# A change to a kernel

A Trainium2 kernel in raw Bass. Each change is traced through the code before it is run; then its result is given, and at the end why.

## The inputs

From the reference program:

~~~python
kernel_name = 'mk_xattn_ffn_d1_seqx_r8_8507f4'
~~~

The reference program's inputs, by name, type and shape:

~~~text
x: float32 [128, 64, 128]
ctx_1024: float32 [128, 64, 128]
L0_xattn_ig_kernel: float32 [384, 4]
L0_xattn_ig_bias: float32 [4]
L0_xattn_fg_kernel: float32 [384, 4]
L0_xattn_fg_bias: float32 [4]
L0_xattn_outnorm_weight: float32 [4, 32]
L0_ffn_ln_gamma: float32 [128]
L0_ffn_ln_beta: float32 [128]
L0_ffn_abel_w: float32 [128, 128]
L0_ffn_abel_b: float32 [128]
L0_ffn_moe_gate_w: float32 [128, 8]
L0_ffn_moe_gate_b: float32 [8]
L0_ffn_ew1: float32 [8, 128, 256]
L0_ffn_eb1: float32 [8, 256]
L0_ffn_ew2: float32 [8, 256, 128]
L0_ffn_eb2: float32 [8, 128]
L0_ffn_gens: float32 [3, 128, 128]
L0_ffn_gc_w: float32 [256, 1]
L0_ffn_gc_b: float32 [1]
~~~

## The kernel

This version passes the check below. Parts that the changes do not touch are left out, as marked.

~~~python
from contextlib import ExitStack
import concourse.bass as bass
from concourse import mybir
F32 = mybir.dt.float32
F32R = mybir.dt.float32r
BF16 = mybir.dt.bfloat16
ALU = mybir.AluOpType
ACT = mybir.ActivationFunctionType
AX_X = mybir.AxisListType.X
P = 128
S = 64
D = 128
NH = 4
DH = D // NH
SEQ = 8
C = 4
T = C * P
E = 8
HID = 256
HF = HID // P
WT_COL = 512 - P
EL_ROWS = 2 * NH + 4
V1 = DH + 1
EPS_NORM = 1e-5
EPS_HEAD = 1e-6
EPS_DEN = 1e-6
QK_SCALE = DH ** -0.5
NEG = -1e30
HALVINGS = 7
DEGREE = 8
NROT = 3
VECTOR_QUERY, VECTOR_ATTEND, VECTOR_NORM, VECTOR_ROUTE, VECTOR_MIX = 4, 5, 14, 14, 1
POOL_ATTEND, POOL_NORM, POOL_MIX = 1, 1, 1
POOL_EYES, POOL_XBD, POOL_STEPS = 3, 4, 16
JOBS, BIAS_JOB = 9, 5
def job_of(e):
    return e + (e > 4)
def job_bank(par, job):
    return 2 + (JOBS * par + job) % 2
class Links:
    def __init__(self, eng, sem, per_tile, tile):
        self.eng, self.sem, self.per_tile, self.base, self.n = eng, sem, per_tile, tile * per_tile, 0
    def __call__(self, ins):
        self.n += 1
        ins.then_inc(self.sem, 1)
        self.eng.wait_ge(self.sem, self.base + self.n)
    def end(self):
        assert self.n == self.per_tile, (self.n, self.per_tile)
def after(eng, sem, value):
    if not isinstance(value, int) or value > 0:
        eng.wait_ge(sem, value)
def build(nc, x, ctx_in, ig_w, ig_b, fg_w, fg_b, onorm_w, ln_g, ln_b, abel_w, abel_b, mg_w, mg_b,
          ew1, eb1, ew2, eb2, gens, gc_w, gc_b, out):
    TILES = x.shape[0] // SEQ
# ... lines 55 to 57 left out
    with ExitStack() as stack:
        def sb(name, shape, dt=F32):
            return stack.enter_context(nc.sbuf_tensor(name, shape, dt))
        def sem(name):
            return stack.enter_context(nc.semaphore(name))
        pa = stack.enter_context(nc.psum_tensor("pa", [P, 4, 512], F32))
        pb = stack.enter_context(nc.psum_tensor("pb", [P, 4, 512], F32))
# ... lines 65 to 76 left out
        w2r = sb("w2r", [P, E * HF, D])
# ... lines 78 to 80 left out
        b2t = sb("b2t", [P, C, E])
        b2m = sb("b2m", [32, C])
        b2b = sb("b2b", [32, C, D])
        b2p = sb("b2p", [96, C, D], F32R)
# ... lines 85 to 102 left out
        rot = sb("rot", [P, 2, D])
# ... lines 104 to 119 left out
        gt = sb("gt", [P, 2 * NH, C])
        gT = sb("gT", [32, P])
# ... lines 122 to 199 left out
        s_setup_v = sem("s_setup_v")
        s_ready_v = sem("s_ready_v")
        s_gat_ps = sem("s_gat_ps")
        s_exp_ps = sem("s_exp_ps")
        s_exp_t = sem("s_exp_t")
        s_exp_u = sem("s_exp_u")
        s_rot_ps = sem("s_rot_ps")
        s_rot = sem("s_rot")
        s_w2_ps = sem("s_w2_ps")
        s_w2t = sem("s_w2t")
        s_w2r = sem("s_w2r")
        s_b1_ps = sem("s_b1_ps")
        s_b1 = sem("s_b1")
        s_b2b = sem("s_b2b")
        s_x = [sem("s_x0"), sem("s_x1")]
        s_c = [sem("s_c0"), sem("s_c1")]
        s_v_query = sem("s_v_query")
        s_v_attend = sem("s_v_attend")
        s_v_route = sem("s_v_route")
        s_v_norm = sem("s_v_norm")
        s_v_mix = sem("s_v_mix")
        s_g_attend = sem("s_g_attend")
        s_g_norm = sem("s_g_norm")
        s_g_mix = sem("s_g_mix")
# ... lines 224 to 234 left out
        s_gT_ps = sem("s_gT_ps")
        s_gT = sem("s_gT")
# ... lines 237 to 250 left out
        s_hm = sem("s_hm")
# ... lines 252 to 287 left out
        EXP_STEPS = DEGREE - 1 + HALVINGS
        N_EARLY = 16 * 12
        block = stack.enter_context(nc.Block())
        @block.sync
        def _(sp):
# ... lines 293 to 304 left out
            def gate_rows(u):
                sp.wait_ge(s_gT, u + 1)
                for j in range(2):
                    sp.dma_start(gr[:, j, :], gT[16 * j:16 * j + 16, :].rearrange("r (b t) -> r b t", b=2)
                                 ).then_inc(s_gr, 16)
            def decay_rows(u):
                sp.wait_ge(s_gs, u + 1)
                sp.dma_start(el[0:2 * NH].bitcast(F32), gs[:, :].bitcast(F32)).then_inc(s_erow, 16)
                for b in range(2):
                    sp.dma_start(er[2 * NH + b:EL_ROWS:2].bitcast(F32), ms[b::2, :].bitcast(F32)
                                 ).then_inc(s_erow, 16)
# ... lines 316 to 320 left out
            def bcast(row, n):
                return row.rearrange("(a n) -> a n", a=1).broadcast_to([P, n])
# ... lines 323 to 346 left out
            gate_rows(1)
            def body(t, par, stored=True):
                load(t + 2, par)
                decay_rows(t + 1)
                if stored:
                    store(t - 2, par)
                gate_rows(t + 2)
# ... lines 354 to 364 left out
        def _(pool):
# ... lines 366 to 409 left out
            def carry():
                g.tensor_tensor(carrier[:, :], mhalf[0:1, 0:1], mhalf[0:1, 0:1], ALU.mult)
            def query_rstd(u):
                pool.wait_ge(s_xvar, u + 1)
                g.tensor_tensor(rstd[:, :], var[:, :], mhalf[:, 0:C], ALU.pow).then_inc(s_xrstd, 1)
# ... lines 415 to 424 left out
            def head_rstd(u):
                pool.wait_ge(s_hvar, u + 1)
                g.tensor_tensor(hrs[:, :], hvar[:, :], mhalf[:, :], ALU.pow).then_inc(s_hrs, 1)
# ... lines 428 to 446 left out
            def gate_abel(t, par):
                after(pool, s_zz, t)
                pool.wait_ge(s_ab, t + 1)
                g.tensor_tensor(z1[:, :, :], ab[:, par], gc1[:, :].unsqueeze(1).broadcast_to([P, C, D]), ALU.mult)
# ... lines 451 to 455 left out
            def mix_terms(t, par):
                g.tensor_tensor(diff[:, :, :], acc[:, par], ab[:, par], ALU.subtract)
                g.tensor_tensor(bab2[:, :, :], base[:, par], ab[:, par], ALU.add).then_inc(s_db, 1)
            def body(t, par, attend=True, norm=True, experts=True, mix=True):
                other = 1 - par
                link_a = Links(pool, s_g_attend, POOL_ATTEND, t + 2)
                link_n = Links(pool, s_g_norm, POOL_NORM, t + 1)
                link_m = Links(pool, s_g_mix, POOL_MIX, t - 1)
                if attend:
                    query_rstd(t + 2)
                if mix:
                    gate_sum(t - 1, other, link_m)
                if norm:
                    head_rstd(t + 1)
                    residual(t + 1, other, link_n)
                if attend:
                    values_split(t + 2, par, link_a)
                if norm:
                    norm_rstd(t + 1)
                if mix:
                    mix_terms(t - 1, other)
                if norm:
                    base_sum(t + 1, other)
                if experts:
                    gate_abel(t, par)
                for stage, link in ((attend, link_a), (norm, link_n), (mix, link_m)):
                    if stage:
                        link.end()
# ... lines 484 to 507 left out
        def _(act):
            a = nc.scalar
            def gelu(t, e):
                for f in range(HF):
                    act.wait_ge(s_h_ps, 16 * t + 2 * e + f + 1)
                    if e >= 2:
                        act.wait_ge(s_y_ps, JOBS * t + job_of(e - 2) + 1)
                    else:
                        after(act, s_y_ps, JOBS * (t - 1) + job_of(e + 6) + 1)
                    a.activation(hT[:, e % 2, f, :], pb[:, f, :], ACT.Gelu, bias=b1[:, e, f:f + 1]).then_inc(s_h, 1)
            def gelu_abel(t, par):
                act.wait_ge(s_abp, t + 1)
                after(act, s_db, t - 1)
                a.activation(ab[:, par], abp[:, :, :], ACT.Gelu).then_inc(s_ab, 1)
            def query_t(u):
                act.wait_ge(s_xqT_ps, u + 1)
                after(act, s_g_ps, u)
                for q in range(2):
                    ins = a.activation(xqT[:, 256 * q:256 * q + 256].rearrange("d (g b s) -> d b g s", g=2, b=2),
                                       pa[:, 0, 256 * q:256 * q + 256].rearrange("d (b g s) -> d b g s", b=2, g=2),
                                       ACT.Copy)
                ins.then_inc(s_xqT, 1)
            def query_heads(u):
                act.wait_ge(s_xqT, u + 1)
                after(act, s_qk, 2 * u)
                for h in range(NH):
                    rows = slice(DH * h, DH * h + DH)
                    ins = a.activation(xbd[rows, :, h, :], pa[rows, 0, :].rearrange("d (b s) -> d b s", b=SEQ),
                                       ACT.Copy)
                ins.then_inc(s_xbd, 1)
            def head_squares(u):
                act.wait_ge(s_hc, u + 1)
                a.activation(hsq[:, :, :], hc[:, :, :], ACT.Square).then_inc(s_hsq, 1)
            def log_sigmoid(u):
                act.wait_ge(s_gr, 32 * u + 32)
                a.activation(fabs[:, :], gr[:, 1, :], ACT.Abs).then_inc(s_fabs, 1)
                act.wait_ge(s_fabs, u + 1)
                a.activation(fexp[:, :], fabs[:, :], ACT.Exp, scale=-1.0).then_inc(s_fexp, 1)
                act.wait_ge(s_fexp, u + 1)
                a.activation(fln[:, :], fexp[:, :], ACT.Ln, bias=1.0).then_inc(s_fln, 1)
            def decay(u):
                act.wait_ge(s_enm_ps, u + 1)
                a.activation(enm[:, :, :].rearrange("p q n -> p (q n)"), pa[:, 2, 0:16], ACT.Exp,
                             scale=-1.0).then_inc(s_enm, 1)
                for n, q in enumerate((1, 0)):
                    act.wait_ge(s_e, 2 * u + n + 1)
                    a.activation(dm[:, 2 * q:2 * q + 2, :].rearrange("p k n -> p (k n)"), pa[:, 2 + q, :],
                                 ACT.Exp).then_inc(s_d, 1)
            def norm_t(u, par):
                act.wait_ge(s_yT_ps, u + 1)
                a.activation(xn[:, par, :], pa[:, 0, :], ACT.Identity, bias=lnb[:, 0:1],
                             scale=lng[:, 0:1]).then_inc(s_xn, 1)
            def route(u):
                act.wait_ge(s_dl, u + 1)
                a.activation(th[:, :], dl[:, :], ACT.Tanh, scale=0.5).then_inc(s_th, 1)
            def mix_gate(t):
                act.wait_ge(s_zs, t + 1)
                a.activation(zt[:, :], zs[:, :], ACT.Tanh, bias=hgcb[:, 0:1], scale=0.5).then_inc(s_zt, 1)
            def exp_square(n):
                act.wait_ge(s_exp_ps, n + 1)
                a.activation(um[:, (n + 1) % 2, :, :].rearrange("p r n -> p (r n)"), pb[:, 1, 0:NROT * P],
                             ACT.Copy).then_inc(s_exp_u, 1)
            def body(t, par, attend=True, norm=True, mix=True, routed=True):
                gelu(t, 0)
                if attend:
                    query_t(t + 2)
                if routed:
                    route(t)
                gelu(t, 1)
                gelu(t, 2)
                if norm:
                    head_squares(t + 1)
                if attend:
                    query_heads(t + 2)
                gelu(t, 3)
                gelu(t, 4)
                if attend:
                    log_sigmoid(t + 2)
                gelu(t, 5)
                if mix:
                    mix_gate(t - 1)
                gelu_abel(t, par)
                gelu(t, 6)
                if attend:
                    decay(t + 2)
                gelu(t, 7)
                if norm:
                    norm_t(t + 1, 1 - par)
            def second_weights(bank, n, dest, done):
                act.wait_ge(s_w2_ps, n + 1)
                a.activation(dest[:, 4 * (n % 4):4 * (n % 4) + 4, :].rearrange("p r n -> p (r n)"), pb[:, bank, :],
                             ACT.Copy).then_inc(done, 1)
            query_t(0)
            act.wait_ge(s_pool, POOL_XBD)
            query_heads(0)
            log_sigmoid(0)
            second_weights(2, 0, w2t, s_w2t)
            second_weights(3, 1, w2t, s_w2t)
            decay(0)
            act.wait_ge(s_w1, 16)
            a.activation(w1h[:, :, :], w1f[:, :, :], ACT.Copy).then_inc(s_w1h, 1)
            query_t(1)
            head_squares(0)
            query_heads(1)
            exp_square(7)
            second_weights(2, 2, w2t, s_w2t)
            second_weights(3, 3, w2t, s_w2t)
            log_sigmoid(1)
            exp_square(8)
            exp_square(9)
            act.wait_ge(s_early, N_EARLY)
            norm_t(0, 0)
            exp_square(10)
            exp_square(11)
            decay(1)
            exp_square(12)
            route(0)
            exp_square(13)
            second_weights(2, 6, w2r, s_w2r)
            second_weights(3, 7, w2r, s_w2r)
            act.wait_ge(s_ready_v, 1)
            body(0, 0, mix=False, routed=False)
            body(1, 1)
            with act.Fori(1, TILES // 2 - 1) as i:
                body(2 * i, 0)
                body(2 * i + 1, 1)
            body(TILES - 2, 0, attend=False)
            body(TILES - 1, 1, attend=False, norm=False)
            mix_gate(TILES - 1)
        @block.vector
        def _(dve):
            v = nc.vector
            g3 = "p r n -> p (r n)"
            steps = 0
            def step(ins):
# ... lines 643 to 646 left out
            def exp_start():
                dve.wait_ge(s_gens, 16)
                dve.wait_ge(s_pool, POOL_EYES)
                dve.wait_ge(s_gat_ps, 1)
                v.tensor_scalar(gat[:, :, :].rearrange(g3), pb[:, 0, 0:NROT * P], 2.0 ** -HALVINGS, None, ALU.mult)
                step(v.tensor_scalar(ga[:, :, :], ga[:, :, :], 2.0 ** -HALVINGS, None, ALU.mult))
                v.scalar_tensor_tensor(out=tm[:, 0], in0=ga[:, :, :], scalar=1.0 / DEGREE, in1=eye3[:, :, :],
                                       op0=ALU.mult, op1=ALU.add).then_inc(s_exp_t, 1)
                v.scalar_tensor_tensor(out=um[:, 0], in0=gat[:, :, :], scalar=1.0 / DEGREE, in1=eye3[:, :, :],
                                       op0=ALU.mult, op1=ALU.add).then_inc(s_exp_u, 1)
            def exp_step(n):
                dve.wait_ge(s_exp_ps, n + 1)
                tn = tm[:, (n + 1) % 2, :, :].rearrange(g3)
                un = um[:, (n + 1) % 2, :, :].rearrange(g3)
                k = DEGREE - 1 - n
                if k > 0:
                    v.scalar_tensor_tensor(out=tn, in0=pb[:, 0, 0:NROT * P], scalar=1.0 / k,
                                           in1=eye3[:, :, :].rearrange(g3), op0=ALU.mult,
                                           op1=ALU.add).then_inc(s_exp_t, 1)
                    v.scalar_tensor_tensor(out=un, in0=pb[:, 1, 0:NROT * P], scalar=1.0 / k,
                                           in1=eye3[:, :, :].rearrange(g3), op0=ALU.mult,
                                           op1=ALU.add).then_inc(s_exp_u, 1)
                else:
                    v.tensor_copy(tn, pb[:, 0, 0:NROT * P]).then_inc(s_exp_t, 1)
            def exp_end():
                for n in range(2):
                    dve.wait_ge(s_rot_ps, n + 1)
                    v.tensor_copy(rot[:, n, :], pb[:, 2 + n, 0:D]).then_inc(s_rot, 1)
            def biases_transposed():
                dve.wait_ge(s_b1_ps, 1)
                v.tensor_copy(b1[:, :, :].rearrange("p e f -> p (e f)"), pb[:, 2, 0:E * HF])
                v.tensor_copy(b2t[:, :, :], pb[:, 2, E * HF:E * HF + E].unsqueeze(1).broadcast_to([P, C, E])
                              ).then_inc(s_b1, 1)
            def expert_weights_turned():
                for n in range(2):
                    dve.wait_ge(s_w2_ps, 4 + n + 1)
                    v.tensor_copy(w2r[:, 4 * n:4 * n + 4, :].rearrange(g3), pb[:, n, :])
                dve.wait_ge(s_b1_ps, 2)
                v.tensor_tensor(b2b[:, :, :], pa[0:32, 1, 0:D].unsqueeze(1).broadcast_to([32, C, D]),
                                b2m[:, :].unsqueeze(2).broadcast_to([32, C, D]), ALU.mult).then_inc(s_b2b, 1)
                dve.wait_ge(s_b2b, 1)
                v.tensor_copy(b2p[0:32, :, :], b2b[:, :, :]).then_inc(s_b2b, 1)
                v.tensor_copy(b2p[32:64, :, :], b2b[:, :, :])
                dve.wait_ge(s_b2b, 2)
                v.tensor_tensor(b2p[64:96, :, :], b2b[:, :, :], b2p[0:32, :, :].bitcast(F32), ALU.subtract
                                ).then_inc(s_ready_v, 1)
            def gate_weights():
                dve.wait_ge(s_gate_w, 64)
                v.tensor_copy(wgq[:, :].rearrange("d (j h) -> d j h", j=2), wgr[:, 0])
                v.tensor_tensor(wgc[:, :].rearrange("d (j h) -> d j h", j=2), wgr[:, 1], wgr[:, 2],
                                ALU.add).then_inc(s_gates_v, 1)
            def fixed_rows():
                dve.wait_ge(s_pool, POOL_STEPS)
                v.tensor_copy(el[:, :, :, :], elc[:, :, :, :])
                v.tensor_copy(er[:, :, :, :], erc[:, :, :, :])
# ... lines 702 to 713 left out
            def query_stats(u, par, link):
                dve.wait_ge(s_x[par], 8 * (u - par) + 16)
                statistics(xs[:, par], link)
                v.tensor_scalar(var[:, :], vr[:, :], EPS_NORM, None, ALU.add).then_inc(s_xvar, 1)
            def query_norm(u, par):
                dve.wait_ge(s_xrstd, u + 1)
                after(dve, s_xqT_ps, u)
                for c in range(C):
                    ins = v.tensor_scalar(xq[:, c, :], xs[:, par, c, :], mean[:, c:c + 1], rstd[:, c:c + 1],
                                          ALU.subtract, ALU.mult)
                ins.then_inc(s_xq, 1)
            def context_t(u):
                dve.wait_ge(s_cT_ps, u + 1)
                after(dve, s_qk, 2 * u)
                v.tensor_copy(cT[:, :], pa[:, 1, :]).then_inc(s_cT, 1)
            def gates_plus_bias(u):
                dve.wait_ge(s_g_ps, u + 1)
                v.tensor_tensor(gt[:, :, :], pa[:, 2, 0:32].rearrange("p (n k) -> p n k", k=C),
                                bg[:, :, :].rearrange("p j h -> p (j h)").unsqueeze(2).broadcast_to([P, 2 * NH, C]),
                                ALU.add).then_inc(s_gt, 1)
            def gates_out(u):
                dve.wait_ge(s_gT_ps, u + 1)
                v.tensor_copy(gT[:, :], pa[0:32, 2, P:2 * P]).then_inc(s_gT, 1)
            def decay_rows(u, link):
                dve.wait_ge(s_fln, u + 1)
                link(v.scalar_tensor_tensor(out=lf[:, :], in0=gr[:, 1, :], scalar=0.0, in1=fln[:, :],
                                            op0=ALU.min, op1=ALU.subtract))
                link(v.tensor_tensor_scan(cum[:, :], ones_row[:, :], lf[:, :], 0.0, ALU.mult, ALU.add))
                link(v.tensor_tensor(av[:, :], gr[:, 0, :], cum[:, :], ALU.subtract))
                link(v.tensor_tensor_scan(mx[:, :], av[:, :], av[:, :], -3.0e38, ALU.max, ALU.max))
                v.tensor_tensor(mld[:, :], cum[:, :], mx[:, :], ALU.add).then_inc(s_mld, 1)
                v.tensor_copy(gs[0:32, :], av[:, :])
                link(v.tensor_scalar(ms[0:32, :], mx[:, :], -1.0, None, ALU.mult))
                v.tensor_tensor(gs[32:64, :], av[:, :], gs[0:32, :].bitcast(F32), ALU.subtract)
                v.scalar_tensor_tensor(out=ms[32:64, :], in0=mx[:, :], scalar=-1.0, in1=ms[0:32, :].bitcast(F32),
                                       op0=ALU.mult, op1=ALU.subtract).then_inc(s_gs, 1)
            def decayed(u):
                after(dve, s_pv, u)
                for n, q in enumerate((1, 0)):
                    dve.wait_ge(s_qk, 2 * u + n + 1)
# ... lines 754 to 758 left out
            def heads(u, link):
                dve.wait_ge(s_pv, u + 1)
                dve.wait_ge(s_enm, u + 1)
                hu = pa[:, 2:4, 0:2 * NH * V1].rearrange("p q (n d) -> p q n d", d=V1)
                link(v.scalar_tensor_tensor(out=den[:, :, :], in0=hu[:, :, :, DH], scalar=-1.0, in1=enm[:, :, :],
                                            op0=ALU.mult, op1=ALU.max))
                link(v.tensor_tensor(den[:, :, :], hu[:, :, :, DH], den[:, :, :], ALU.max))
                link(v.tensor_scalar(den[:, :, :], den[:, :, :], EPS_DEN, None, ALU.add))
                link(v.reciprocal(den[:, :, :], den[:, :, :]))
                for q in range(2):
                    ins = v.tensor_tensor(
                        hm[:, 2 * NH * q:2 * NH * q + 2 * NH, :].rearrange("p (b h) d -> p h b d", b=2),
                        hu[:, q, :, 0:DH].rearrange("p (h b) d -> p h b d", b=2),
                        den[:, q, :].rearrange("p (h b) -> p h b", b=2).unsqueeze(3).broadcast_to([P, NH, 2, DH]),
                        ALU.mult)
                ins.then_inc(s_hm, 1)
                dve.wait_ge(s_hm, u + 1)
                link(v.reduce_sum(hsum[:, :], hm[:, :, :], AX_X))
                link(v.tensor_scalar(hmean[:, :], hsum[:, :], -1.0 / DH, None, ALU.mult))
                v.tensor_tensor(hc[:, :, :], hm[:, :, :], hmean[:, :].unsqueeze(2).broadcast_to([P, C * NH, DH]),
                                ALU.add).then_inc(s_hc, 1)
            def head_variance(u, link):
                dve.wait_ge(s_hsq, u + 1)
                link(v.reduce_sum(hsum[:, :], hsq[:, :, :], AX_X))
                v.tensor_scalar(hvar[:, :], hsum[:, :], 1.0 / DH, EPS_HEAD, ALU.mult, ALU.add).then_inc(s_hvar, 1)
            def head_scale(u):
                dve.wait_ge(s_hrs, u + 1)
                v.tensor_tensor(ha[:, :, :], hc[:, :, :], hrs[:, :].unsqueeze(2).broadcast_to([P, C * NH, DH]),
                                ALU.mult).then_inc(s_ha, 1)
            def norm_stats(u, link):
                dve.wait_ge(s_x1, u + 1)
                statistics(x1, link)
                v.tensor_scalar(v2[:, :], vr[:, :], EPS_NORM, None, ALU.add).then_inc(s_v2, 1)
            def second_variance(u, link):
                dve.wait_ge(s_r1, u + 1)
                link(v.tensor_tensor(rr[:, :], r1[:, :], r1[:, :], ALU.mult))
                link(v.tensor_tensor(rr[:, :], rr[:, :], vr[:, :], ALU.mult))
                v.tensor_scalar(v2e[:, :], rr[:, :], EPS_NORM, None, ALU.add).then_inc(s_v2e, 1)
                v.scalar_tensor_tensor(out=nm[:, :], in0=mean[:, :], scalar=-1.0, in1=r1[:, :],
                                       op0=ALU.mult, op1=ALU.mult)
                v.tensor_scalar(p1[:, :], r1[:, :], 1.0, None, ALU.add).then_inc(s_nm, 1)
# ... lines 800 to 813 left out
                def row(m):
                    return m[:, :].unsqueeze(2).broadcast_to([P, C, E])
# ... lines 816 to 849 left out
            def weights_t(u):
                dve.wait_ge(s_wT_ps, u + 1)
                weights = pa[0:32, 3, WT_COL:WT_COL + P]
                v.tensor_copy(wT[0:32, :], weights).then_inc(s_wTh, 1)
                v.tensor_copy(wT[64:96, :], weights)
                dve.wait_ge(s_wTh, u + 1)
                v.tensor_tensor(wT[32:64, :], weights, wT[0:32, :].bitcast(F32), ALU.subtract).then_inc(s_wT, 1)
            def second_bias(t, par):
                dve.wait_ge(s_y, JOBS * t + BIAS_JOB)
                dve.wait_ge(s_y_ps, JOBS * t + BIAS_JOB + 1)
                v.tensor_tensor(acc[:, par], pb[:, job_bank(par, BIAS_JOB), :].rearrange("p (c d) -> p c d", c=C),
                                acc[:, par], ALU.add).then_inc(s_y, 1)
            def expert(t, par, e):
                job = job_of(e)
                if e == 0:
                    after(dve, s_db, t - 1)
                    dve.wait_ge(s_w, t + 1)
                else:
                    dve.wait_ge(s_y, JOBS * t + job)
                dve.wait_ge(s_y_ps, JOBS * t + job + 1)
                for c in range(C):
                    product, weight = pb[:, job_bank(par, job), D * c:D * c + D], wr[:, par, c, e:e + 1]
                    if e == 0:
                        ins = v.tensor_scalar(acc[:, par, c, :], product, weight, None, ALU.mult)
                    else:
                        ins = v.scalar_tensor_tensor(out=acc[:, par, c, :], in0=product, scalar=weight,
                                                     in1=acc[:, par, c, :], op0=ALU.mult, op1=ALU.add)
                ins.then_inc(s_y, 1)
            def mix_gate(t):
                dve.wait_ge(s_zz, t + 1)
                v.reduce_sum(zs[:, :], zz[:, :, :], AX_X).then_inc(s_zs, 1)
            def mixed(t, par, link):
# ... lines 882 to 888 left out
                ins.then_inc(s_res, 1)
            def turn(t, par, attend=True, route=True, experts=True):
                link_q = Links(dve, s_v_query, VECTOR_QUERY, t + 2)
                link_r = Links(dve, s_v_route, VECTOR_ROUTE, t)
# ... lines 893 to 899 left out
                if route:
                    first_expert(t, link_r)
                if experts:
                    expert(t - 1, 1 - par, 6)
                if attend:
                    context_t(t + 2)
                if route:
                    second_expert(t, link_r)
                if experts:
                    expert(t - 1, 1 - par, 7)
                if route:
                    expert_weights(t, par, link_r)
                    link_r.end()
            def main(t, par, attend=True, norm=True, mix=True):
                w, u, other = t + 2, t + 1, 1 - par
                link_a = Links(dve, s_v_attend, VECTOR_ATTEND, w)
                link_n = Links(dve, s_v_norm, VECTOR_NORM, u)
                link_m = Links(dve, s_v_mix, VECTOR_MIX, t - 1)
                if norm:
                    heads(u, link_n)
                expert(t, par, 0)
                if norm:
                    head_variance(u, link_n)
                if attend:
                    gates_plus_bias(w)
                expert(t, par, 1)
                if attend:
                    gates_out(w)
                if norm:
                    head_scale(u)
                expert(t, par, 2)
                weights_t(t)
                expert(t, par, 3)
                if norm:
                    norm_stats(u, link_n)
                if mix:
                    mix_gate(t - 1)
                if attend:
                    decay_rows(w, link_a)
                if norm:
                    second_variance(u, link_n)
                expert(t, par, 4)
                if norm:
                    norm_apply(u, link_n)
                second_bias(t, par)
                if attend:
                    decayed(w)
                expert(t, par, 5)
                if mix:
                    mixed(t - 1, other, link_m)
                for stage, link in ((attend, link_a), (norm, link_n), (mix, link_m)):
                    if stage:
                        link.end()
            link_a = Links(dve, s_v_attend, VECTOR_ATTEND, 0)
            query_stats(0, 0, Links(dve, s_v_query, VECTOR_QUERY, 0))
            query_norm(0, 0)
            exp_start()
            context_t(0)
            gate_weights()
            exp_step(0)
            gates_plus_bias(0)
            gates_out(0)
            exp_step(1)
            exp_step(2)
            fixed_rows()
            decay_rows(0, link_a)
            exp_step(3)
            query_stats(1, 1, Links(dve, s_v_query, VECTOR_QUERY, 1))
            query_norm(1, 1)
            decayed(0)
            exp_step(4)
            link_a.end()
            link_a = Links(dve, s_v_attend, VECTOR_ATTEND, 1)
            link_n = Links(dve, s_v_norm, VECTOR_NORM, 0)
            context_t(1)
            heads(0, link_n)
            exp_step(5)
            head_variance(0, link_n)
            gates_plus_bias(1)
            gates_out(1)
            exp_step(6)
            head_scale(0)
            exp_step(7)
            norm_stats(0, link_n)
            exp_step(8)
            second_variance(0, link_n)
            decay_rows(1, link_a)
            norm_apply(0, link_n)
            exp_step(9)
            link_r = Links(dve, s_v_route, VECTOR_ROUTE, 0)
            norm_split(0, 0, link_r)
            dve.wait_ge(s_early, N_EARLY)
            v.tensor_scalar(hgcb[:, :], gcb[:, :], 0.5, None, ALU.mult)
            exp_step(10)
            first_expert(0, link_r)
            biases_transposed()
            exp_step(11)
            exp_step(12)
            decayed(1)
            second_expert(0, link_r)
# ... lines 1000 to 1024 left out
        def _(pe):
            m = nc.tensor
            def exp_start():
                pe.wait_ge(s_gens, 16)
                pe.wait_ge(s_pool, 2)
                for n in range(NROT):
                    ins = m.transpose(pb[:, 0, P * n:P * n + P], ga[:, n, :], ident[:, :])
                ins.then_inc(s_gat_ps, 1)
            def exp_step(n):
                pe.wait_ge(s_exp_t, n + 1)
                pe.wait_ge(s_exp_u, n + 1)
                for r in range(NROT):
                    t_, u_ = tm[:, n % 2, r, :], um[:, n % 2, r, :]
                    squaring = n >= DEGREE - 1
                    m.matmul(pb[:, 0, P * r:P * r + P], u_ if squaring else gat[:, r, :], t_, start=True, stop=True)
                    ins = m.matmul(pb[:, 1, P * r:P * r + P], t_ if squaring else ga[:, r, :], u_,
                                   start=True, stop=True)
                ins.then_inc(s_exp_ps, 1)
            def exp_end():
                fin = EXP_STEPS % 2
                pe.wait_ge(s_b1, 1)
                pe.wait_ge(s_exp_t, EXP_STEPS + 1)
                pe.wait_ge(s_exp_u, EXP_STEPS + 1)
                m.matmul(pb[:, 2, 0:D], um[:, fin, 1, :], tm[:, fin, 2, :], start=True, stop=True).then_inc(s_rot_ps, 1)
                pe.wait_ge(s_rot, 1)
                m.matmul(pb[:, 3, 0:D], um[:, fin, 0, :], rot[:, 0, :], start=True, stop=True).then_inc(s_rot_ps, 1)
            def second_weights_t(half):
                pe.wait_ge(s_w2, 16)
                if half == 1:
                    pe.wait_ge(s_w2t, 2)
                for n in range(E):
                    ins = m.transpose(pb[:, 2 + n // 4, P * (n % 4):P * (n % 4) + P], w2s[:, E * half + n, :],
                                      ident[:, :])
                    if n % 4 == 3:
                        ins.then_inc(s_w2_ps, 1)
            def biases_t():
                pe.wait_ge(s_early, N_EARLY)
                pe.wait_ge(s_w2t, 4)
                m.transpose(pb[:, 2, 0:E * HF], b1row[:, :], ident[0:E * HF, 0:E * HF])
                m.transpose(pb[:, 2, E * HF:E * HF + E], b2s[:, :], ident[0:E, 0:E]).then_inc(s_b1_ps, 1)
            def expert_weights_turned():
                pe.wait_ge(s_rot, 2)
                for n in range(E * HF):
                    ins = m.matmul(pb[:, n // 4, P * (n % 4):P * (n % 4) + P], w2t[:, n, :], rot[:, 1, :],
                                   start=True, stop=True)
                    if n % 4 == 3:
                        ins.then_inc(s_w2_ps, 1)
                m.matmul(pa[0:32, 1, 0:D], b2t[:, :, :].rearrange("p c e -> p (c e)"), rot[:, 1, :],
                         start=True, stop=True).then_inc(s_b1_ps, 1)
            def transposes(u, par):
                pe.wait_ge(s_xq, u + 1)
                after(pe, s_ct, 2 * u)
                after(pe, s_abp, u - 1)
                for c in range(C):
                    ins = m.transpose(pa[:, 0, P * c:P * c + P], xq[:, c, :], ident[:, :])
                ins.then_inc(s_xqT_ps, 1)
                pe.wait_ge(s_c[par], 32 * (u - par) + 64)
                for k in range(C):
                    ins = m.transpose(pa[:, 1, P * k:P * k + P], cs[:, par, k, :], ident[:, :])
                ins.then_inc(s_cT_ps, 1)
            def gates(u):
                pe.wait_ge(s_xqT, u + 1)
                pe.wait_ge(s_cT, u + 1)
                after(pe, s_hm, u)
                for k in range(C):
                    out_ = pa[:, 2, 0:32].rearrange("p (n k) -> p k n", k=C)[:, k]
                    m.matmul(out_, xqT[:, P * k:P * k + P], wgq[:, :], start=True, stop=False)
                    ins = m.matmul(out_, cT[:, P * k:P * k + P], wgc[:, :], start=False, stop=True)
                ins.then_inc(s_g_ps, 1)
            def gates_t(u):
                pe.wait_ge(s_gt, u + 1)
                m.transpose(pa[0:32, 2, P:2 * P], gt[:, :, :].rearrange("p n k -> p (n k)"),
                            ident[:, :]).then_inc(s_gT_ps, 1)
            def scores(u):
                pe.wait_ge(s_xbd, u + 1)
                for q in (1, 0):
                    for g in range(2):
                        for b in range(2):
                            k = 2 * q + g
                            ins = m.matmul(pa[S * b:S * b + S, q, 256 * g:256 * g + 256],
                                           cT[:, P * k + S * b:P * k + S * b + S],
                                           xbd[:, 4 * q + 2 * b + g, :, :].rearrange("d h s -> d (h s)"),
                                           start=True, stop=True)
                    ins.then_inc(s_qk, 1)
            def exponents(u, q):
                if q == 1:
                    pe.wait_ge(s_mld, u + 1)
                    for g in range(2):
                        pick = ident[0:32, 0:32].rearrange("r (h q g b) -> r g q h b", h=NH, q=2, g=2)[:, g]
                        for n in range(2):
                            ins = m.matmul(pa[S * g:S * g + S, 2, 8 * n:8 * n + 8], mld[:, :], pick[:, n],
                                           start=True, stop=True)
                    ins.then_inc(s_enm_ps, 1)
                    pe.wait_ge(s_erow, 48 * u + 48)
                else:
                    pe.wait_ge(s_enm, u + 1)
                for g in range(2):
                    k = 2 * q + g
                    o = pa[:, 2 + q, 256 * g:256 * g + 256]
                    m.matmul(o, el[:, k].rearrange("r b t -> r (b t)"),
                             er[:, :, k, :], start=True, stop=False)
                    ins = m.matmul(o, ident_b[:, :], causal[:, :, :].rearrange("p h s -> p (h s)"),
                                   start=False, stop=True)
                ins.then_inc(s_e, 1)
            def values(u):
                pe.wait_ge(s_vbd, u + 1)
                for n, q in enumerate((1, 0)):
                    pe.wait_ge(s_ct, 2 * u + n + 1)
                    for g in range(2):
                        k = 2 * q + g
                        for h in range(NH):
                            ins = m.matmul(pa[S * g:S * g + S, 2 + q, 2 * V1 * h:2 * V1 * h + 2 * V1],
                                           ct[:, k, S * h:S * h + S],
                                           vbd[:, k, h].rearrange("p b d -> p (b d)"), start=True, stop=True)
                ins.then_inc(s_pv, 1)
            def norm_t(u):
                pe.wait_ge(s_yh, u + 1)
                for c in range(C):
                    ins = m.transpose(pa[:, 0, P * c:P * c + P], yh[:, c, :], ident[:, :])
                ins.then_inc(s_yT_ps, 1)
            def logits(u, par):
                pe.wait_ge(s_xn, u + 1)
                for c in range(C):
                    bank, col = (1, (D + E) * c) if c < 3 else (0, 0)
                    ins = m.matmul(pa[:, bank, col:col + D + E], xn[:, par, P * c:P * c + P], wabg[:, :],
                                   start=True, stop=True)
                ins.then_inc(s_lg_ps, 1)
            def weights_t(t, par):
                pe.wait_ge(s_w, t + 1)
                m.transpose(pa[0:32, 3, WT_COL:WT_COL + P], wr[:, par].rearrange("p c e -> p (c e)"),
                            ident[:, :]).then_inc(s_wT_ps, 1)
            def second_bias(t, par):
                pe.wait_ge(s_wT, t + 1)
                pe.wait_ge(s_y, JOBS * t + BIAS_JOB - 1)
                m.matmul(pb[:, job_bank(par, BIAS_JOB), :], wT[:, :], b2p[:, :, :].rearrange("r c d -> r (c d)"),
                         start=True, stop=True).then_inc(s_y_ps, 1)
            def hidden(t, par, e):
                if e == 0:
                    pe.wait_ge(s_xns, t + 1)
                for f in range(HF):
                    after(pe, s_h, 16 * t + max(0, 2 * e + f - 1))
                    cols = slice(P * f, P * f + P)
                    m.matmul(pb[:, f, :], w1l[:, e, cols], xnh[:, par, :], start=True, stop=False)
                    m.matmul(pb[:, f, :], w1h[:, e, cols], xnl[:, par, :], start=False, stop=False)
                    m.matmul(pb[:, f, :], w1h[:, e, cols], xnh[:, par, :], start=False,
                             stop=True).then_inc(s_h_ps, 1)
            def output(t, par, e):
                job = job_of(e)
                after(pe, s_y, JOBS * t + job - 1)
                pe.wait_ge(s_h, 16 * t + 2 * e + 2)
                for c in range(C):
                    for f in range(HF):
                        ins = m.matmul(pb[:, job_bank(par, job), D * c:D * c + D], hT[:, e % 2, f, P * c:P * c + P],
                                       w2r[:, HF * e + f, :], start=(f == 0), stop=(f == HF - 1))
                ins.then_inc(s_y_ps, 1)
            def body(t, par, attend=True, norm=True, experts=True):
                w, u, other = t + 2, t + 1, 1 - par
                if experts:
                    hidden(t, par, 0)
                if attend:
                    transposes(w, par)
                if experts:
                    hidden(t, par, 1)
                    output(t, par, 0)
                    hidden(t, par, 2)
                if attend:
                    gates(w)
                if experts:
                    output(t, par, 1)
                if attend:
                    gates_t(w)
                if experts:
                    hidden(t, par, 3)
                    output(t, par, 2)
                    weights_t(t, par)
                    hidden(t, par, 4)
                    output(t, par, 3)
                if attend:
                    scores(w)
                if experts:
                    hidden(t, par, 5)
                    output(t, par, 4)
                    hidden(t, par, 6)
                    second_bias(t, par)
                if attend:
                    exponents(w, 1)
                if experts:
                    output(t, par, 5)
                if attend:
                    exponents(w, 0)
                if experts:
                    hidden(t, par, 7)
                if attend:
                    values(w)
                if norm:
                    norm_t(u)
                if experts:
                    output(t, par, 6)
                if norm:
                    logits(u, other)
                if experts:
                    output(t, par, 7)
            pe.wait_ge(s_pool, 2)
            transposes(0, 0)
            exp_start()
            exp_step(0)
            pe.wait_ge(s_gates_v, 1)
            gates(0)
            gates_t(0)
            exp_step(1)
            scores(0)
            exp_step(2)
            second_weights_t(0)
            exp_step(3)
            pe.wait_ge(s_pool, POOL_STEPS)
            exponents(0, 1)
            exponents(0, 0)
            exp_step(4)
            values(0)
            transposes(1, 1)
            exp_step(5)
            gates(1)
            gates_t(1)
            exp_step(6)
            second_weights_t(1)
            exp_step(7)
            exp_step(8)
            exp_step(9)
            pe.wait_ge(s_xbd, 2)
            norm_t(0)
            exp_step(10)
            pe.wait_ge(s_early, N_EARLY)
            logits(0, 0)
            pe.wait_ge(s_abp, 1)
            scores(1)
            biases_t()
            exp_step(11)
            exponents(1, 1)
            exp_step(12)
            exponents(1, 0)
            exp_step(13)
            values(1)
            exp_end()
            expert_weights_turned()
            pe.wait_ge(s_ready_v, 1)
            pe.wait_ge(s_w2r, 2)
            pe.wait_ge(s_w1l, 1)
            body(0, 0)
            body(1, 1)
            with pe.Fori(1, TILES // 2 - 1) as i:
                body(2 * i, 0)
                body(2 * i + 1, 1)
            body(TILES - 2, 0, attend=False)
            body(TILES - 1, 1, attend=False, norm=False)
_INS = ['x', 'ctx_1024', 'L0_xattn_ig_kernel', 'L0_xattn_ig_bias', 'L0_xattn_fg_kernel', 'L0_xattn_fg_bias',
# ... lines 1280 to 1282 left out
def kernel(**inputs):
# ... lines 1284 to 1289 left out
    for name in _INS:
        a = _np.ascontiguousarray(inputs[name])
        arrays[f"in_{name}_dram"] = a
        args.append(nc.dram_tensor(f"in_{name}_dram", a.shape, _mybir.dt.from_np(a.dtype), kind="ExternalInput").ap())
    shape = inputs["x"].shape
    args.append(nc.dram_tensor("out_0_dram", shape, _mybir.dt.float32, kind="ExternalOutput").ap())
# ... lines 1296 to 1299 left out
~~~

## The check

Each version is built for the chip and then run in the instruction-level simulator with its race detector on. The run must end, and the outputs must be finite and agree with the reference within bounds. A version can fail by a data race, a semaphore race, a deadlock, NaN or inf, wrong values, a read of memory that it has not written, or a refusal by the build. The simulator fills memory that was never written with NaN and refuses most reads of bytes that still belong to an earlier tile.

## Change 1, to the kernel above

~~~diff
--- before.py
+++ after.py
@@ -211,6 +211,8 @@
         s_b1_ps = sem("s_b1_ps")
         s_b1 = sem("s_b1")
         s_b2b = sem("s_b2b")
+        s_b2h = sem("s_b2h")
+        s_b2l = sem("s_b2l")
         s_x = [sem("s_x0"), sem("s_x1")]
         s_c = [sem("s_c0"), sem("s_c1")]
         s_v_query = sem("s_v_query")
@@ -535,6 +537,9 @@
                     ins = a.activation(xbd[rows, :, h, :], pa[rows, 0, :].rearrange("d (b s) -> d b s", b=SEQ),
                                        ACT.Copy)
                 ins.then_inc(s_xbd, 1)
+            def gates_out(u):
+                act.wait_ge(s_gT_ps, u + 1)
+                a.activation(gT[:, :], pa[0:32, 1, P:2 * P], ACT.Copy).then_inc(s_gT, 1)
             def head_squares(u):
                 act.wait_ge(s_hc, u + 1)
                 a.activation(hsq[:, :, :], hc[:, :, :], ACT.Square).then_inc(s_hsq, 1)
@@ -574,15 +579,17 @@
                 if routed:
                     route(t)
                 gelu(t, 1)
+                if attend:
+                    gates_out(t + 2)
                 gelu(t, 2)
                 if norm:
                     head_squares(t + 1)
                 if attend:
                     query_heads(t + 2)
                 gelu(t, 3)
+                if attend:
+                    log_sigmoid(t + 2)
                 gelu(t, 4)
-                if attend:
-                    log_sigmoid(t + 2)
                 gelu(t, 5)
                 if mix:
                     mix_gate(t - 1)
@@ -600,6 +607,7 @@
             query_t(0)
             act.wait_ge(s_pool, POOL_XBD)
             query_heads(0)
+            gates_out(0)
             log_sigmoid(0)
             second_weights(2, 0, w2t, s_w2t)
             second_weights(3, 1, w2t, s_w2t)
@@ -607,6 +615,7 @@
             act.wait_ge(s_w1, 16)
             a.activation(w1h[:, :, :], w1f[:, :, :], ACT.Copy).then_inc(s_w1h, 1)
             query_t(1)
+            gates_out(1)
             head_squares(0)
             query_heads(1)
             exp_square(7)
@@ -625,7 +634,10 @@
             exp_square(13)
             second_weights(2, 6, w2r, s_w2r)
             second_weights(3, 7, w2r, s_w2r)
-            act.wait_ge(s_ready_v, 1)
+            act.wait_ge(s_b2b, 1)
+            a.activation(b2p[0:32, :, :], b2b[:, :, :], ACT.Copy).then_inc(s_b2h, 1)
+            a.activation(b2p[32:64, :, :], b2b[:, :, :], ACT.Copy).then_inc(s_b2h, 1)
+            act.wait_ge(s_b1, 1)
             body(0, 0, mix=False, routed=False)
             body(1, 1)
             with act.Fori(1, TILES // 2 - 1) as i:
@@ -678,18 +690,15 @@
                 v.tensor_copy(b2t[:, :, :], pb[:, 2, E * HF:E * HF + E].unsqueeze(1).broadcast_to([P, C, E])
                               ).then_inc(s_b1, 1)
             def expert_weights_turned():
-                for n in range(2):
-                    dve.wait_ge(s_w2_ps, 4 + n + 1)
-                    v.tensor_copy(w2r[:, 4 * n:4 * n + 4, :].rearrange(g3), pb[:, n, :])
                 dve.wait_ge(s_b1_ps, 2)
                 v.tensor_tensor(b2b[:, :, :], pa[0:32, 1, 0:D].unsqueeze(1).broadcast_to([32, C, D]),
                                 b2m[:, :].unsqueeze(2).broadcast_to([32, C, D]), ALU.mult).then_inc(s_b2b, 1)
-                dve.wait_ge(s_b2b, 1)
-                v.tensor_copy(b2p[0:32, :, :], b2b[:, :, :]).then_inc(s_b2b, 1)
-                v.tensor_copy(b2p[32:64, :, :], b2b[:, :, :])
-                dve.wait_ge(s_b2b, 2)
+                for n in range(2):
+                    dve.wait_ge(s_w2_ps, 4 + n + 1)
+                    v.tensor_copy(w2r[:, 4 * n:4 * n + 4, :].rearrange(g3), pb[:, n, :]).then_inc(s_ready_v, 1)
+                dve.wait_ge(s_b2h, 1)
                 v.tensor_tensor(b2p[64:96, :, :], b2b[:, :, :], b2p[0:32, :, :].bitcast(F32), ALU.subtract
-                                ).then_inc(s_ready_v, 1)
+                                ).then_inc(s_b2l, 1)
             def gate_weights():
                 dve.wait_ge(s_gate_w, 64)
                 v.tensor_copy(wgq[:, :].rearrange("d (j h) -> d j h", j=2), wgr[:, 0])
@@ -728,12 +737,9 @@
                 v.tensor_copy(cT[:, :], pa[:, 1, :]).then_inc(s_cT, 1)
             def gates_plus_bias(u):
                 dve.wait_ge(s_g_ps, u + 1)
-                v.tensor_tensor(gt[:, :, :], pa[:, 2, 0:32].rearrange("p (n k) -> p n k", k=C),
+                v.tensor_tensor(gt[:, :, :], pa[:, 1, 0:32].rearrange("p (n k) -> p n k", k=C),
                                 bg[:, :, :].rearrange("p j h -> p (j h)").unsqueeze(2).broadcast_to([P, 2 * NH, C]),
                                 ALU.add).then_inc(s_gt, 1)
-            def gates_out(u):
-                dve.wait_ge(s_gT_ps, u + 1)
-                v.tensor_copy(gT[:, :], pa[0:32, 2, P:2 * P]).then_inc(s_gT, 1)
             def decay_rows(u, link):
                 dve.wait_ge(s_fln, u + 1)
                 link(v.scalar_tensor_tensor(out=lf[:, :], in0=gr[:, 1, :], scalar=0.0, in1=fln[:, :],
@@ -915,27 +921,25 @@
                 link_a = Links(dve, s_v_attend, VECTOR_ATTEND, w)
                 link_n = Links(dve, s_v_norm, VECTOR_NORM, u)
                 link_m = Links(dve, s_v_mix, VECTOR_MIX, t - 1)
+                if attend:
+                    gates_plus_bias(w)
                 if norm:
                     heads(u, link_n)
                 expert(t, par, 0)
                 if norm:
                     head_variance(u, link_n)
-                if attend:
-                    gates_plus_bias(w)
                 expert(t, par, 1)
-                if attend:
-                    gates_out(w)
                 if norm:
                     head_scale(u)
                 expert(t, par, 2)
                 weights_t(t)
                 expert(t, par, 3)
+                if attend:
+                    decay_rows(w, link_a)
                 if norm:
                     norm_stats(u, link_n)
                 if mix:
                     mix_gate(t - 1)
-                if attend:
-                    decay_rows(w, link_a)
                 if norm:
                     second_variance(u, link_n)
                 expert(t, par, 4)
@@ -956,9 +960,8 @@
             exp_start()
             context_t(0)
             gate_weights()
+            gates_plus_bias(0)
             exp_step(0)
-            gates_plus_bias(0)
-            gates_out(0)
             exp_step(1)
             exp_step(2)
             fixed_rows()
@@ -973,10 +976,9 @@
             link_n = Links(dve, s_v_norm, VECTOR_NORM, 0)
             context_t(1)
             heads(0, link_n)
+            gates_plus_bias(1)
             exp_step(5)
             head_variance(0, link_n)
-            gates_plus_bias(1)
-            gates_out(1)
             exp_step(6)
             head_scale(0)
             exp_step(7)
@@ -1064,13 +1066,13 @@
                 m.transpose(pb[:, 2, E * HF:E * HF + E], b2s[:, :], ident[0:E, 0:E]).then_inc(s_b1_ps, 1)
             def expert_weights_turned():
                 pe.wait_ge(s_rot, 2)
+                m.matmul(pa[0:32, 1, 0:D], b2t[:, :, :].rearrange("p c e -> p (c e)"), rot[:, 1, :],
+                         start=True, stop=True).then_inc(s_b1_ps, 1)
                 for n in range(E * HF):
                     ins = m.matmul(pb[:, n // 4, P * (n % 4):P * (n % 4) + P], w2t[:, n, :], rot[:, 1, :],
                                    start=True, stop=True)
                     if n % 4 == 3:
                         ins.then_inc(s_w2_ps, 1)
-                m.matmul(pa[0:32, 1, 0:D], b2t[:, :, :].rearrange("p c e -> p (c e)"), rot[:, 1, :],
-                         start=True, stop=True).then_inc(s_b1_ps, 1)
             def transposes(u, par):
                 pe.wait_ge(s_xq, u + 1)
                 after(pe, s_ct, 2 * u)
@@ -1085,18 +1087,18 @@
             def gates(u):
                 pe.wait_ge(s_xqT, u + 1)
                 pe.wait_ge(s_cT, u + 1)
-                after(pe, s_hm, u)
                 for k in range(C):
-                    out_ = pa[:, 2, 0:32].rearrange("p (n k) -> p k n", k=C)[:, k]
+                    out_ = pa[:, 1, 0:32].rearrange("p (n k) -> p k n", k=C)[:, k]
                     m.matmul(out_, xqT[:, P * k:P * k + P], wgq[:, :], start=True, stop=False)
                     ins = m.matmul(out_, cT[:, P * k:P * k + P], wgc[:, :], start=False, stop=True)
                 ins.then_inc(s_g_ps, 1)
             def gates_t(u):
                 pe.wait_ge(s_gt, u + 1)
-                m.transpose(pa[0:32, 2, P:2 * P], gt[:, :, :].rearrange("p n k -> p (n k)"),
+                m.transpose(pa[0:32, 1, P:2 * P], gt[:, :, :].rearrange("p n k -> p (n k)"),
                             ident[:, :]).then_inc(s_gT_ps, 1)
             def scores(u):
                 pe.wait_ge(s_xbd, u + 1)
+                pe.wait_ge(s_gT, u + 1)
                 for q in (1, 0):
                     for g in range(2):
                         for b in range(2):
@@ -1109,6 +1111,7 @@
             def exponents(u, q):
                 if q == 1:
                     pe.wait_ge(s_mld, u + 1)
+                    after(pe, s_hm, u)
                     for g in range(2):
                         pick = ident[0:32, 0:32].rearrange("r (h q g b) -> r g q h b", h=NH, q=2, g=2)[:, g]
                         for n in range(2):
@@ -1154,6 +1157,8 @@
                 m.transpose(pa[0:32, 3, WT_COL:WT_COL + P], wr[:, par].rearrange("p c e -> p (c e)"),
                             ident[:, :]).then_inc(s_wT_ps, 1)
             def second_bias(t, par):
+                pe.wait_ge(s_b2h, 2)
+                pe.wait_ge(s_b2l, 1)
                 pe.wait_ge(s_wT, t + 1)
                 pe.wait_ge(s_y, JOBS * t + BIAS_JOB - 1)
                 m.matmul(pb[:, job_bank(par, BIAS_JOB), :], wT[:, :], b2p[:, :, :].rearrange("r c d -> r (c d)"),
@@ -1186,13 +1191,14 @@
                 if experts:
                     hidden(t, par, 1)
                     output(t, par, 0)
-                    hidden(t, par, 2)
                 if attend:
                     gates(w)
                 if experts:
+                    hidden(t, par, 2)
+                if attend:
+                    gates_t(w)
+                if experts:
                     output(t, par, 1)
-                if attend:
-                    gates_t(w)
                 if experts:
                     hidden(t, par, 3)
                     output(t, par, 2)
@@ -1227,9 +1233,9 @@
             pe.wait_ge(s_pool, 2)
             transposes(0, 0)
             exp_start()
-            exp_step(0)
             pe.wait_ge(s_gates_v, 1)
             gates(0)
+            exp_step(0)
             gates_t(0)
             exp_step(1)
             scores(0)
@@ -1242,8 +1248,8 @@
             exp_step(4)
             values(0)
             transposes(1, 1)
+            gates(1)
             exp_step(5)
-            gates(1)
             gates_t(1)
             exp_step(6)
             second_weights_t(1)
@@ -1251,6 +1257,7 @@
             exp_step(8)
             exp_step(9)
             pe.wait_ge(s_xbd, 2)
+            pe.wait_ge(s_gT, 2)
             norm_t(0)
             exp_step(10)
             pe.wait_ge(s_early, N_EARLY)
@@ -1266,7 +1273,8 @@
             values(1)
             exp_end()
             expert_weights_turned()
-            pe.wait_ge(s_ready_v, 1)
+            pe.wait_ge(s_b2b, 1)
+            pe.wait_ge(s_ready_v, 2)
             pe.wait_ge(s_w2r, 2)
             pe.wait_ge(s_w1l, 1)
             body(0, 0)
~~~

### Trace

1. The hunks in order.
   - Two semaphores are added, `s_b2h` and `s_b2l`.
   - ACT gains `gates_out`, which reads `pa[0:32, 1, P:2 * P]`, writes `gT` and increments `s_gT`.
   - ACT body: `gates_out(t + 2)` goes after `gelu(t, 1)`, and `log_sigmoid(t + 2)` moves ahead of `gelu(t, 4)`.
   - ACT setup: `gates_out(0)` and `gates_out(1)`. The tail now waits on `s_b2b`, writes `b2p[0:32]` and `b2p[32:64]`, and waits `s_b1` in place of `s_ready_v`.
   - DVE `expert_weights_turned`: `b2b` first, then the `w2r` copies with `s_ready_v` to 2, then `b2p[64:96]` after `s_b2h`.
   - DVE `gates_plus_bias` reads bank 1; DVE `gates_out` is removed.
   - DVE `main`: `gates_plus_bias(w)` goes first and `decay_rows(w)` precedes `norm_stats`. Setup order shifts to match.
   - PE: the bias matmul goes first; gates and their transpose move to `pa` bank 1; the `s_hm` wait moves from `gates` to `exponents`; `scores` waits `s_gT`; `second_bias` waits `s_b2h` and `s_b2l`; setup and body are reordered, with new waits on `s_gT` and `s_b2b`.

2. Is bank 1 free when `gates(u)` writes it? The bank holds the context transposes. `gates` keeps `pe.wait_ge(s_cT, u + 1)`, and that increment sits on `v.tensor_copy(cT[:, :], pa[:, 1, :])`, so the copy has landed. DVE reads columns 0:32 after `s_g_ps`; `gates_t` writes columns 128:256 only after `s_gt`; ACT reads them after `s_gT_ps`. No two engines share the bank at any of these points. Each k runs start then accumulate back to back, so no accumulation group is open when the next start clears the bank's bits.

3. Who next writes bank 1 after ACT's read? In the body it is `scores(w)`, now behind `pe.wait_ge(s_gT, u + 1)`. In setup for u = 1, `logits(0, 0)` comes first, and `pe.wait_ge(s_gT, 2)` stands ahead of it. `norm_t(0)` writes bank 0, covered by `s_xbd` 2. The overwrite is ordered.

4. The `s_hm` wait left `gates`. What now orders `heads(t+1)`, which reads banks 2 and 3, before later PE writes there? `exponents(w, 1)` waits `s_hm >= t+2`, which is tile t+1's increment. An earlier writer exists, though: `weights_t(t)` writes `pa[0:32, 3, 384:512]`, in the bank `heads` reads at columns 0:264. It follows `output(t, 2)`, whose wait is `s_y >= 9t + 1`. That value comes from `expert(t, par, 0)`, which DVE issues after `heads(u)`, and `heads` itself executes `dve.wait_ge(s_hm, u + 1)`. For t = 0: `s_y` 1, after `s_hm` 2. For t = 5: `s_y` 46, after `s_hm` 7. The last tile has no heads. In setup, `exponents(1, 1)` waits `s_hm` 1. The removed wait is replaced at every writer.

5. Can the early `gates_plus_bias(w)` deadlock DVE? It needs PE `gates(w)`, which follows `hidden(t,0)`, `transposes(w)`, `hidden(t,1)` and `output(t,0)`. `output(t,0)` waits `s_y >= 9t - 1`, given by `expert(t-1, ., 6)` in `turn`, and `s_h` 16t+2 from `gelu(t,0)`. `s_cT` comes from `context_t(t + 2)` in `turn`; `s_xqT` comes from ACT after `gelu(t,0)`. None of these needs `heads` or `expert(t, par, 0)`. The calls of `turn` and `main` are left out; their order is taken to be unchanged.

6. ACT `gates_out(w)` before `gelu(t,2)`: `gates_t(w)` follows `hidden(t,2)`, which needs `s_h` 16t+4 at most, met by `gelu(t,1)`. Then `gelu(t,2)` needs `output(t,0)`, already issued. `output(t,1)` now follows `gates_t`, which needs only the first DVE step of `main`. `log_sigmoid(w)` after `gelu(t,3)` needs the gate DMAs; DVE `decay_rows(w)` follows `expert(t,3)`, which needs `output(t,3)` and `s_h` 16t+8, from that same `gelu(t,3)`. No cycle forms.

7. Setup order. PE: `exp_start`, `gates(0)`, `exp_step(0)`, `gates_t(0)`. DVE: `exp_start`, `context_t(0)`, `gate_weights`, `gates_plus_bias(0)`, `exp_step(0)`. Each wait looks backward. For u = 1, PE runs `gates(1)`, `exp_step(5)`, `gates_t(1)`; `exp_step(5)` needs DVE's `exp_step(4)`, done before `heads(0)`. ACT passes `gates_out(1)`, then `head_squares(0)`, which releases DVE `head_variance(0)`. That closes too.

8. Does the engine change for `gT` lose a write-after-read edge? `gT` is read by the `gate_rows(u)` DMAs; ACT overwrites it in `gates_out(u + 1)`, after its own `log_sigmoid(u)` waited `s_gr` 32u+32. By the Trainium skill's DMA page the full increment means the data has landed, so the reads are over. `gr` and `fln` were read by DVE `decay_rows(u)`; the next `gate_rows` hangs on `s_gT`, `s_gT_ps`, `s_gt` and so on `gates_plus_bias(u + 1)`, which DVE issues after that function's linked reads.

9. `gt` lost the DVE wait on `s_gT_ps`. The next write waits `s_g_ps`, from PE `gates(u + 1)`, issued after `gates_t(u)`; the Trainium skill's TensorE page says MATMULs start and complete in program order. Besides, `decay_rows(u)` already waits on a chain through `s_gT`.

10. `decay_rows(w)` earlier: `mld`, `gs` and `ms` of tile w-1 were consumed before `s_pv` of w-1, which `heads(u)` waited for ahead of it. Its five links still equal `VECTOR_ATTEND`, on a semaphore separate from the norm links.

11. The bias path. PE's matmul into `pa[0:32, 1, 0:D]` follows `values(1)`, which waited `s_ct` 4, so `decayed(1)` is done with bank 1; `b2t` is ready by `s_b1`. DVE reads it and increments `s_b2b`; PE waits `s_b2b` 1 before `body(0, 0)` and its `transposes(2)`. ACT copies `b2b` to two 32-row blocks with starts at 0 and 32, both SBUF. DVE forms the low part after `s_b2h` 1, and PE reads `b2p` after `s_b2h` 2 and `s_b2l` 1. Rows stay high, high, low against `wT` high, low, high. ACT waits on DVE's earlier `b2b` only, so DVE's later wait on `s_b2h` makes no cycle.

12. `s_ready_v` now reaches 2 after both `w2r` copies out of `pb` banks 0 and 1, and PE waits for 2 before `hidden(0, 0, 0)`. Banks 2 and 3 are covered by `s_w2r` 2. ACT's `s_b1` 1 covers `b1`, written just before on the in-order Vector queue; `hgcb` is written earlier still. `gelu` reads `pb` only after `s_h_ps`. Each new semaphore has one incrementing engine, so no wait can be met by a different increment.

13. Weighing: no fault was found in the printed lines. The riskiest change is dropping `s_hm` from `gates` while `weights_t` writes bank 3; `after(pe, s_y, JOBS * t + job - 1)` in `output(t, 2)` closes it. Residual risk lies in the left-out call order on DVE and in a left-out user of `s_ready_v`. The forecast is a pass.

Verdict before the run: it passes the check (chance of passing: 86 in 100).

### Result

The version passed the check.

## Why change 1 passed

A near version failed with a data race:

~~~text
PsumBankConflict: PSUM bank conflict (core 0): PE WRITE(pa) and the earlier DVE READ(pa) both use PSUM bank 1, partitions 0-31, and nothing orders them: the earlier instruction is DVE instruction #164 and engine PE is only synchronized with DVE instructions through #163.
Prior Instruction I-1509 : DVE TensorTensor wait:S[s_b1_ps]>=2 out=[dt.float32@b2b_set:[[512, 32], [1, 512]]] in=[dt.float32@pa_set+512:[[2048, 32], [0, 4], [1, 128]], dt.float32@b2m_set:[[4, 32], [1, 4], [0, 128]]] op=AluOpType.mult  update:S[s_b2b]++1
[cut]
~~~

From that version to this one (the hunks that bear on the fault; 8 others are left out):

~~~diff
--- before.py
+++ after.py
@@ -691,10 +691,10 @@
                               ).then_inc(s_b1, 1)
             def expert_weights_turned():
+                dve.wait_ge(s_b1_ps, 2)
+                v.tensor_tensor(b2b[:, :, :], pa[0:32, 1, 0:D].unsqueeze(1).broadcast_to([32, C, D]),
+                                b2m[:, :].unsqueeze(2).broadcast_to([32, C, D]), ALU.mult).then_inc(s_b2b, 1)
                 for n in range(2):
                     dve.wait_ge(s_w2_ps, 4 + n + 1)
                     v.tensor_copy(w2r[:, 4 * n:4 * n + 4, :].rearrange(g3), pb[:, n, :]).then_inc(s_ready_v, 1)
-                dve.wait_ge(s_b1_ps, 2)
-                v.tensor_tensor(b2b[:, :, :], pa[0:32, 1, 0:D].unsqueeze(1).broadcast_to([32, C, D]),
-                                b2m[:, :].unsqueeze(2).broadcast_to([32, C, D]), ALU.mult).then_inc(s_b2b, 1)
                 dve.wait_ge(s_b2h, 1)
                 v.tensor_tensor(b2p[64:96, :, :], b2b[:, :, :], b2p[0:32, :, :].bitcast(F32), ALU.subtract
@@ -1272,4 +1274,5 @@
             exp_end()
             expert_weights_turned()
+            pe.wait_ge(s_b2b, 1)
             pe.wait_ge(s_ready_v, 2)
             pe.wait_ge(s_w2r, 2)
~~~

The place most likely to break is `pa` bank 1 at the end of setup. PE puts the bias product in `pa[0:32, 1, 0:D]`, DVE reads it to form `b2b`, and `transposes(2, 0)` in `body(0, 0)` soon overwrites the bank.

In the near version DVE made `b2b` after both `w2r` copies, while PE had no wait on `s_b2b` there, and its `pe.wait_ge(s_ready_v, 2)` was met by the second copy. The message agrees. The unordered read is DVE instruction #164, which updates `s_b2b`, and PE was synchronized only through #163, likely that copy. The PE write is cut off; likely it is the context transpose into `pa[:, 1, ...]`.

The passing version adds `pe.wait_ge(s_b2b, 1)`, met by the read itself. It also issues `b2b` ahead of the copies that raise `s_ready_v`. No run with only one of the two is shown.

The rule comes from the message: a PE write and a DVE read of one bank and the same partitions need an order. The Trainium skill's PSUM page states the same per bank and quadrant. The old kernel was protected because `s_ready_v` rose only on `b2p[64:96]`, after `b2b`.

The gates moved into bank 1 are ordered too, by `s_cT`, `s_gt`, `s_gT_ps`, and by `s_gT` ahead of `scores` and `logits(0, 0)`.

On a chip. No chip run of this version is shown, and a pass in the simulator leaves that open.

The trace in hindsight. Step 11 decided it: "PE waits `s_b2b` 1 before `body(0, 0)` and its `transposes(2)`" is the very edge the near version lacked. Recounted: `output(t, 2)` waits 9t + 1, which is 46 at t = 5; the 9t - 1 of `output(t, 0)` is met by expert 6 of the tile before; `decay_rows` has five links; `s_h` needs are 16t + 4 and 16t + 8. Step 5 rested on the left-out call order of `turn` and `main`, and step 13 left open an unseen user of `s_ready_v`; the pass settles both for the simulator. Step 13 named the `weights_t` bank 3 access as riskiest, whereas the near run broke at bank 1.

To carry over. When a semaphore that stood for the end of a block is moved to an earlier instruction of that block, check every PSUM bank the block reads after the new increment, and find the wait that orders each read before the next PE write to that bank.
